# A change to a kernel

A Trainium2 kernel in Tile for eight cores. Each change is traced through the code before it is run; then its result is given, and at the end why.

## The reference

~~~python
import numpy as np
import jax
import jax.numpy as jnp
def _softmax(x, axis=-1):
    return jax.nn.softmax(x, axis=axis)
def _gelu(x):
    return jax.nn.gelu(x, approximate=True)
def _silu(x):
    return jax.nn.silu(x)
def _sigmoid(x):
    return jax.nn.sigmoid(x)
def _layernorm(x, axis=-1, eps=1e-05):
    m = jnp.mean(x, axis=axis, keepdims=True)
    v = jnp.var(x, axis=axis, keepdims=True)
    return (x - m) / jnp.sqrt(v + eps)
def _scatter_add(tgt, idx, src, axis=0):
    return tgt.at[idx].add(src)
def _segment_sum(src, seg, n):
    return jax.ops.segment_sum(src, seg, n)
kernel_name = 'mk_macaron_d1_jaxref_r4_2dcbd9'
def setup_float32(seed: int=0):
    np.random.seed(seed)
    _w = jnp.asarray
    def _L0_attn_setup():
        import jax, jax.numpy as jnp
        import numpy as np
        B, S, E, H, KVH = (2, 256, 512, 16, 4)
        D = E // H
        RATIO = H // KVH
        NEG = -1e+30
        EPS = 1e-08
        LAM_INIT = 0.8 - 0.6 * float(np.exp(-0.3 * 0))
        def _rope(t):
            d2 = t.shape[-1]
            theta = 1.0 / 10000.0 ** (jnp.arange(0, d2, 2, dtype=jnp.float32) / d2)
            ang = jnp.arange(t.shape[1], dtype=jnp.float32)[:, None] * theta[None, :]
            cos = jnp.cos(ang)[None, :, None, :]
            sin = jnp.sin(ang)[None, :, None, :]
            tr = t.reshape(*t.shape[:-1], d2 // 2, 2)
            re, im = (tr[..., 0], tr[..., 1])
            out = jnp.stack([re * cos - im * sin, re * sin + im * cos], axis=-1)
            return out.reshape(t.shape)
        key = jax.random.key(0)
        ks = jax.random.split(key, 10)
        sc = 0.02
        return {'x': jax.random.normal(ks[0], (B, S, E), jnp.float32), 'Wq': jax.random.normal(ks[1], (E, 2 * H * D), jnp.float32) * sc, 'Wk': jax.random.normal(ks[2], (E, 2 * KVH * D), jnp.float32) * sc, 'Wv': jax.random.normal(ks[3], (E, KVH * D), jnp.float32) * sc, 'Wo': jax.random.normal(ks[4], (E, E), jnp.float32) * sc, 'lq1': jax.random.normal(ks[5], (H, D), jnp.float32) * 0.1, 'lq2': jax.random.normal(ks[6], (H, D), jnp.float32) * 0.1, 'lk1': jax.random.normal(ks[7], (H, D), jnp.float32) * 0.1, 'lk2': jax.random.normal(ks[8], (H, D), jnp.float32) * 0.1, 'rms_w': jnp.ones((D,), jnp.float32)}
    _L0_attn_in = _L0_attn_setup()
    def _L0_ffn_setup():
        import jax, jax.numpy as jnp
        import numpy as np
        NUM_EXPERTS = 16
        C = 1.0
        key = jax.random.key(0)
        k1, k2, k3 = jax.random.split(key, 3)
        b, s, h = (4, 512, 512)
        return {'x': jax.random.normal(k1, (b, s, h), dtype=jnp.float32), 'router_w': jax.random.normal(k2, (h, NUM_EXPERTS), dtype=jnp.float32) * 0.02, 'router_b': jnp.zeros((NUM_EXPERTS,), dtype=jnp.float32), 'expert_w': jax.random.normal(k3, (h, h), dtype=jnp.float32) * 0.02, 'expert_b': jnp.zeros((h,), dtype=jnp.float32)}
    _L0_ffn_in = _L0_ffn_setup()
    _d = {'L0_attn_x': _L0_attn_in['x'], 'L0_attn_Wq': _L0_attn_in['Wq'], 'L0_attn_Wk': _L0_attn_in['Wk'], 'L0_attn_Wv': _L0_attn_in['Wv'], 'L0_attn_Wo': _L0_attn_in['Wo'], 'L0_attn_lq1': _L0_attn_in['lq1'], 'L0_attn_lq2': _L0_attn_in['lq2'], 'L0_attn_lk1': _L0_attn_in['lk1'], 'L0_attn_lk2': _L0_attn_in['lk2'], 'L0_attn_rms_w': _L0_attn_in['rms_w'], 'L0_ffn_router_w': _L0_ffn_in['router_w'], 'L0_ffn_router_b': _L0_ffn_in['router_b'], 'L0_ffn_expert_w': _L0_ffn_in['expert_w'], 'L0_ffn_expert_b': _L0_ffn_in['expert_b']}
    _x0 = _d['L0_attn_x']
    _d['L0_attn_x'] = jax.random.normal(jax.random.fold_in(jax.random.key(0), 1), (8, 512, 512), dtype=_x0.dtype)
    del _x0
    return _d
def reference_float32(L0_attn_x, L0_attn_Wq, L0_attn_Wk, L0_attn_Wv, L0_attn_Wo, L0_attn_lq1, L0_attn_lq2, L0_attn_lk1, L0_attn_lk2, L0_attn_rms_w, L0_ffn_router_w, L0_ffn_router_b, L0_ffn_expert_w, L0_ffn_expert_b):
    def _L0_attn_ref(x, Wq, Wk, Wv, Wo, lq1, lq2, lk1, lk2, rms_w):
        import jax, jax.numpy as jnp
        import numpy as np
        B, S, E, H, KVH = (2, 256, 512, 16, 4)
        D = E // H
        RATIO = H // KVH
        NEG = -1e+30
        EPS = 1e-08
        LAM_INIT = 0.8 - 0.6 * float(np.exp(-0.3 * 0))
        def _rope(t):
            d2 = t.shape[-1]
            theta = 1.0 / 10000.0 ** (jnp.arange(0, d2, 2, dtype=jnp.float32) / d2)
            ang = jnp.arange(t.shape[1], dtype=jnp.float32)[:, None] * theta[None, :]
            cos = jnp.cos(ang)[None, :, None, :]
            sin = jnp.sin(ang)[None, :, None, :]
            tr = t.reshape(*t.shape[:-1], d2 // 2, 2)
            re, im = (tr[..., 0], tr[..., 1])
            out = jnp.stack([re * cos - im * sin, re * sin + im * cos], axis=-1)
            return out.reshape(t.shape)
        b, s, _ = x.shape
        q = (x @ Wq).reshape(b, s, H, 2 * D)
        k = (x @ Wk).reshape(b, s, KVH, 2 * D)
        v = (x @ Wv).reshape(b, s, KVH, D)
        q = _rope(q)
        k = _rope(k)
        k = jnp.repeat(k, RATIO, axis=2)
        v = jnp.repeat(v, RATIO, axis=2)
        qd = q.reshape(b, s, H, 2, D)
        kd = k.reshape(b, s, H, 2, D)
        energy = jnp.einsum('bqhad,bkhad->bahqk', qd, kd)
        causal = jnp.triu(jnp.ones((s, s), dtype=bool), 1)
        energy = jnp.where(causal, NEG, energy)
        scores = jax.nn.softmax(energy / np.sqrt(D), axis=-1)
        lam = (jnp.exp(jnp.sum(lq1 * lk1, -1)) - jnp.exp(jnp.sum(lq2 * lk2, -1)) + LAM_INIT)[None, :, None, None]
        diff = scores[:, 0] - lam * scores[:, 1]
        diff = jnp.where(causal, NEG, diff)
        diff = jax.nn.softmax(diff, axis=-1)
        att = jnp.einsum('bhqv,bvhd->bqhd', diff, v)
        att = att * jax.lax.rsqrt(jnp.mean(att * att, axis=-1, keepdims=True) + EPS) * rms_w
        att = att * (1.0 - LAM_INIT)
        return att.reshape(b, s, E) @ Wo
    def _L0_ffn_ref(x, router_w, router_b, expert_w, expert_b):
        import jax, jax.numpy as jnp
        import numpy as np
        NUM_EXPERTS = 16
        C = 1.0
        b, s, h = x.shape
        bs = b * s
        k = min(int(bs * C / NUM_EXPERTS), bs)
        xf = x.reshape(bs, h)
        logits = xf @ router_w + router_b
        S = jax.nn.softmax(logits, axis=-1)
        G, idx = jax.lax.top_k(S.T, k)
        tokens = xf[idx]
        out = jnp.einsum('ekh,hd->ekd', tokens, expert_w) + expert_b
        weighted = G[..., None] * out
        y = jnp.zeros((bs, h), dtype=x.dtype).at[idx.reshape(-1)].add(weighted.reshape(-1, h))
        return y.reshape(b, s, h)
    x = L0_attn_x
    x = x + 0.5 * _L0_ffn_ref(_layernorm(x, axis=-1), L0_ffn_router_w, L0_ffn_router_b, L0_ffn_expert_w, L0_ffn_expert_b)
    x = x + _L0_attn_ref(_layernorm(x, axis=-1), L0_attn_Wq, L0_attn_Wk, L0_attn_Wv, L0_attn_Wo, L0_attn_lq1, L0_attn_lq2, L0_attn_lk1, L0_attn_lk2, L0_attn_rms_w)
    x = x + 0.5 * _L0_ffn_ref(_layernorm(x, axis=-1), L0_ffn_router_w, L0_ffn_router_b, L0_ffn_expert_w, L0_ffn_expert_b)
    return x
_drawn_inputs = setup_float32
def setup_float32(seed=0):
    import zlib
    import numpy as np
    out = dict(_drawn_inputs(seed))
    spreads = {'L0_attn_rms_w': (1.0, 0.2), 'L0_ffn_router_b': (0.0, 0.8), 'L0_ffn_expert_b': (0.0, 0.1)}
    factors = {'L0_attn_Wq': 8.0,
     'L0_attn_Wk': 8.0,
     'L0_attn_lq1': 8.0,
     'L0_attn_lq2': 8.0,
     'L0_attn_lk1': 8.0,
     'L0_attn_lk2': 8.0}
    for name, (base, spread) in spreads.items():
        noise = np.random.default_rng([zlib.crc32(name.encode()), seed]).standard_normal(out[name].shape)
        drawn = base * np.exp(spread * noise) if base else spread * noise
        out[name] = jnp.asarray(drawn.astype(out[name].dtype))
    for name, factor in factors.items():
        out[name] = (out[name] * factor).astype(out[name].dtype)
    return out
def setup_inputs():
    return {k: jnp.asarray(v).astype(jnp.bfloat16) for k, v in setup_float32(0).items()}
def reference(**inputs):
    out = reference_float32(**{k: v.astype(jnp.float32) for k, v in inputs.items()})
    return jax.tree.map(lambda v: v.astype(jnp.bfloat16), out)
~~~

## The kernel

This version passes the check below. Parts that the changes do not touch are left out, as marked.

~~~python
import contextlib
import numpy as np
import ml_dtypes
import concourse.tile as tile
import concourse.bass as bass
from concourse import mybir
F32 = mybir.dt.float32
F16 = mybir.dt.float16
BF16 = mybir.dt.bfloat16
I32 = mybir.dt.int32
ALU = mybir.AluOpType
ACTF = mybir.ActivationFunctionType
AX = mybir.AxisListType
B, S, E, H, KVH, D = 8, 512, 512, 16, 4, 32
NE = 16
LAM_INIT = 0.8 - 0.6 * float(np.exp(-0.3 * 0))
NEG = -1e30
RG = [list(range(8))]
def input_shard_spec():
    return {"L0_attn_x": (("core_a", "core_b", "hbm"), None, None)}
def _consts():
    p = np.arange(128)
# ... lines 23 to 32 stand in the diff
    for scale in (1.0,):
        for a in range(2):
            theta = (1.0 / 10000.0 ** (np.arange(0, 64, 2, dtype=np.float32) / 64)).astype(np.float32)
            th = theta[a * 16 + d // 2]
            ang = th[:, None] * tok[None, :]
            sign = np.where(d % 2 == 0, -1.0, 1.0)[:, None]
            tabs += [np.cos(ang) * scale, np.sin(ang) * sign * scale]
    rope = np.concatenate(tabs, axis=1).astype(np.float32)
    e_ = p // 64
    part = (p // 16) % 4
    thr = p % 16
    k16 = np.arange(16)
    selr = np.zeros((128, 256), np.float32)
    for r2 in range(2):
        for k in range(16):
            R, e = k // 2, k % 2
            selr[k, r2 * 128:(r2 + 1) * 128] = ((e_ == e) & (part * 2 + r2 == R))
    blk = (e_[:, None] == e_[None, :]).astype(np.float32)
    oht = (thr[:, None] == k16[None, :]).astype(np.float32)
    ohe = (e_[:, None] == np.arange(2)[None, :]).astype(np.float32)
    pick = np.zeros((128, 128), np.float32)
    pick[0, :] = 1
    pick[64, :] = 1
    lamsel = np.zeros((128, 128), np.float32)
    lamoh = np.zeros((128, 4), np.float32)
    for h in range(16):
# ... lines 59 to 65 stand in the diff
        ci[:, r] = thr.astype(np.int64) << (26 - 4 * r)
    return cb, rope, cf, ci, c16
def kernel(tc, ins, outs):
    nc = tc.nc
    out = outs[0]
    x_in = ins["L0_attn_x"]
    cb_np, rope_np, cf_np, ci_np, c16_np = _consts()
    cb_d = nc.inline_tensor(cb_np, name="kc_bf")
    rope_d = nc.inline_tensor(rope_np, name="kc_rope")
    cf_d = nc.inline_tensor(cf_np, name="kc_f32")
    ci_d = nc.inline_tensor(ci_np, name="kc_i32")
    c16_d = nc.inline_tensor(c16_np, name="kc_f16")
    pid = nc.sync.partition_id()
# ... lines 79 to 90 stand in the diff
            (nc.scalar if t % 2 else nc.sync).dma_start(out=x_sb[:, t, :], in_=x_in[0][128 * t:128 * t + 128, :])
        rw = P1.tile([128, 4, 16], BF16, name="rw")
        nc.scalar.dma_start(out=rw[:], in_=ins["L0_ffn_router_w"].rearrange("(c p) n -> p c n", p=128))
        rb = P1.tile([1, 16], BF16, name="rb")
        nc.scalar.dma_start(out=rb[:], in_=ins["L0_ffn_router_b"].rearrange("(o n) -> o n", o=1))
        cf = P1.tile([128, cf_np.shape[1]], F32, name="cf")
        nc.sync.dma_start(out=cf[:], in_=cf_d[:])
        be = P1.tile([1, 512], BF16, name="be")
        nc.scalar.dma_start(out=be[:], in_=ins["L0_ffn_expert_b"].rearrange("(o n) -> o n", o=1))
        We = P1.tile([128, 4, 512], BF16, name="We")
        nc.sync.dma_start(out=We[:], in_=ins["L0_ffn_expert_w"].rearrange("(c p) n -> p c n", p=128))
        ci = P1.tile([128, 8], I32, name="ci")
        nc.scalar.dma_start(out=ci[:], in_=ci_d[:])
        c16 = P1.tile([128, 16], F16, name="c16")
        nc.scalar.dma_start(out=c16[:], in_=c16_d[:])
        lq = P1.tile([16, 4, 32], BF16, name="lq")
        for i, nm in enumerate(["lq1", "lk1", "lq2", "lk2"]):
            nc.scalar.dma_start(out=lq[:, i, :], in_=ins["L0_attn_" + nm][:, :])
        Wk = P1.tile([128, 4, 256], BF16, name="Wk")
        nc.sync.dma_start(out=Wk[:], in_=ins["L0_attn_Wk"].rearrange("(c p) n -> p c n", p=128))
        Wq = P1.tile([128, 4, 1024], BF16, name="Wq")
        nc.sync.dma_start(out=Wq[:], in_=ins["L0_attn_Wq"].rearrange("(c p) n -> p c n", p=128))
        Wv = P1.tile([128, 4, 128], BF16, name="Wv")
        nc.sync.dma_start(out=Wv[:], in_=ins["L0_attn_Wv"].rearrange("(c p) n -> p c n", p=128))
        rope = P1.tile([128, 4, 512], F32, name="rope")
        nc.sync.dma_start(out=rope[:], in_=rope_d[:].rearrange("p (a n) -> p a n", a=4))
        Wo = P1.tile([128, 4, 512], BF16, name="Wo")
        rmsw = P1.tile([128, 1], BF16, name="rmsw")
        for g in range(4):
            nc.sync.dma_start(out=Wo[32 * g:32 * g + 32, :, :],
                              in_=ins["L0_attn_Wo"][128 * g:128 * g + 128, :].rearrange("(h d) n -> d h n", h=4))
            nc.sync.dma_start(out=rmsw[32 * g:32 * g + 32, :], in_=ins["L0_attn_rms_w"].rearrange("(d o) -> d o", o=1))
        ident = cb[:, 0:128]
# ... lines 124 to 129 stand in the diff
        pick = cf[:, 402:530]
        lamsel = cf[:, 530:658]
        lamoh = cf[:, 658:662]
        m32f = cf[:, 662:694]
        mhalf = cf[:, 694:758]
        state = {}
        def weight_prep():
            csr_ps = PM.tile([128, 16], F32, name="csr_ps", tag="mm")
            for c in range(4):
                nc.tensor.matmul(csr_ps[:], ones, rw[:, c, :], start=(c == 0), stop=(c == 3))
            rb_ps = PM.tile([128, 16], F32, name="rb_ps", tag="mm")
            nc.tensor.matmul(rb_ps[:], ones[0:1, :], rb[:], start=True, stop=True)
            csr = P1.tile([128, 16], F32, name="csr")
            nc.vector.tensor_scalar(out=csr[:], in0=csr_ps[:], scalar1=-1.0, scalar2=None, op0=ALU.mult)
            rbb = P1.tile([128, 16], F32, name="rbb")
            nc.vector.tensor_copy(rbb[:], rb_ps[:])
            state["csr"], state["rbb"] = csr, rbb
        def weight_prep2():
            ce_ps = PM.tile([128, 512], F32, name="ce_ps", tag="mm")
            for c in range(4):
                nc.tensor.matmul(ce_ps[:], ones, We[:, c, :], start=(c == 0), stop=(c == 3))
            Wec = P1.tile([128, 4, 512], BF16, name="Wec")
            for c in range(4):
                nc.vector.scalar_tensor_tensor(out=Wec[:, c, :], in0=ce_ps[:], scalar=-1.0 / 512, in1=We[:, c, :], op0=ALU.mult, op1=ALU.add)
            be_ps = PM.tile([128, 512], F32, name="be_ps", tag="mm")
            nc.tensor.matmul(be_ps[:], ones[0:1, :], be[:], start=True, stop=True)
            beh = P1.tile([128, 512], F32, name="beh")
            nc.scalar.mul(beh[:], be_ps[:], 0.5)
            state["Wec"], state["beh"] = Wec, beh
        def attn_prep():
            Wqp = P1.tile([128, 4, 2, 2, 4, 128], BF16, name="Wqp", tag="big")
            Wkp = P1.tile([128, 4, 2, 2, 128], BF16, name="Wkp")
            for c in range(4):
                for a in range(2):
# ... lines 164 to 168 left out
                    for w in range(2):
                        nc.scalar.copy(Wkp[:, c, 1, a, :].rearrange("p (g i w) -> p g i w", g=4, w=2)[:, :, :, w],
                                      Wkp[:, c, 0, a, :].rearrange("p (g i w) -> p g i w", g=4, w=2)[:, :, :, 1 - w])
                        nc.scalar.copy(Wqp[:, c, 1, a, :, :].rearrange("p h (i w) -> p (h i) w", w=2)[:, :, w],
                                      Wqp[:, c, 0, a, :, :].rearrange("p h (i w) -> p (h i) w", w=2)[:, :, 1 - w])
            ropek = P1.tile([128, 4, 512], F32, name="ropek")
            for i in range(4):
                nc.gpsimd.tensor_scalar(out=ropek[:, i, :], in0=rope[:, i, :], scalar1=float(1.0 / np.sqrt(D)), scalar2=None, op0=ALU.mult)
            rmsws = P1.tile([128, 1], F32, name="rmsws")
            nc.gpsimd.tensor_scalar(out=rmsws[:], in0=rmsw[:], scalar1=float(1.0 - LAM_INIT), scalar2=None, op0=ALU.mult)
            lp = W.tile([16, 2, 32], F32, name="lp")
            nc.gpsimd.tensor_mul(lp[:, 0, :], lq[:, 0, :], lq[:, 1, :])
            nc.gpsimd.tensor_mul(lp[:, 1, :], lq[:, 2, :], lq[:, 3, :])
            ls = W.tile([16, 2], F32, name="ls")
            nc.vector.tensor_reduce(out=ls[:], in_=lp[:], axis=AX.X, op=ALU.add)
            le = W.tile([16, 2], F32, name="le")
            nc.scalar.activation(le[:], ls[:], ACTF.Exp)
            lamh = W.tile([16, 1], F32, name="lamh")
            nc.vector.scalar_tensor_tensor(out=lamh[:], in0=le[:, 0:1], scalar=LAM_INIT, in1=le[:, 1:2], op0=ALU.add, op1=ALU.subtract)
            lamr = W.tile([16, 4], F32, name="lamr")
            nc.vector.tensor_scalar(out=lamr[:], in0=lamoh[0:16, :], scalar1=lamh[:], scalar2=None, op0=ALU.mult)
            lam_ps = PM.tile([128, 4], F32, name="lam_ps", tag="mm")
# ... lines 191 to 196 stand in the diff
        def stats(tag):
            st = P1.tile([128, 4, 6], F32, name="st" + tag)
            mv = P1.tile([128, 4, 2], F32, name="mv" + tag)
            ve = P1.tile([128, 4], F32, name="ve" + tag)
            rstd = P1.tile([128, 4], F32, name="rstd" + tag)
            def f(t, src):
                nc.vector.bn_stats(st[:, t, :], src)
                nc.vector.bn_aggr(mv[:, t, :], st[:, t, :])
                nc.gpsimd.tensor_scalar(out=ve[:, t:t + 1], in0=mv[:, t, 1:2], scalar1=1e-5, scalar2=None, op0=ALU.add)
                nc.gpsimd.tensor_tensor(out=rstd[:, t:t + 1], in0=ve[:, t:t + 1], in1=mhalf[:, 0:1], op=ALU.pow)
            return f, mv, rstd
        def transpose_tile(sb, dst, t, eng):
            tp = PM.tile([128, 4, 128], BF16, name="tp", tag="mm")
            for c in range(4):
                nc.tensor.transpose(tp[:, c, :], sb[:, c * 128:(c + 1) * 128], ident)
            if eng is nc.scalar:
                eng.copy(dst[:, :, t * 128:(t + 1) * 128], tp[:])
            else:
                eng.tensor_copy(dst[:, :, t * 128:(t + 1) * 128], tp[:])
        class FFN:
# ... lines 217 to 225 left out
            def pre(self, t, src, hi, lo, eng):
# ... lines 227 to 230 left out
                lg = PM.tile([128, 16], F32, name="lg", tag="mm")
                Ts = [self.hiT] + ([self.loT] if lo is not None else [])
                for i, T in enumerate(Ts):
                    for c in range(4):
                        nc.tensor.matmul(lg[:], T[:, c, t * 128:(t + 1) * 128], rw[:, c, :], start=(i == 0 and c == 0), stop=(i == len(Ts) - 1 and c == 3))
                l1 = W.tile([128, 16], F32, name="l1")
                nc.vector.scalar_tensor_tensor(out=l1[:], in0=state["csr"][:], scalar=self.mv[:, t, 0:1], in1=lg[:], op0=ALU.mult, op1=ALU.add)
                l2 = W.tile([128, 16], F32, name="l2")
                nc.vector.scalar_tensor_tensor(out=l2[:], in0=l1[:], scalar=self.rstd[:, t:t + 1], in1=state["rbb"][:], op0=ALU.mult, op1=ALU.add)
                mx = W.tile([128, 1], F32, name="lmx")
                nc.vector.tensor_reduce(out=mx[:], in_=l2[:], axis=AX.X, op=ALU.max, negate=True)
                ex = W.tile([128, 16], F32, name="lexp")
                sm = W.tile([128, 1], F32, name="lsm")
                nc.scalar.activation(ex[:], l2[:], ACTF.Exp, bias=mx[:], scale=1.0, accum_out=sm[:])
                rs = W.tile([128, 1], F32, name="lrs")
                nc.vector.reciprocal(rs[:], sm[:])
                nc.vector.tensor_scalar(out=self.Sx[:, t, :], in0=ex[:], scalar1=rs[:], scalar2=None, op0=ALU.mult)
                stp = PM.tile([16, 128], F32, name="stp", tag="mm")
                nc.tensor.transpose(stp[:], self.Sx[:, t, :], identf)
                nc.vector.tensor_copy(self.ST[:, t * 128:(t + 1) * 128], stp[:])
            def expert(self, t):
                nc.gpsimd.tensor_scalar(out=self.rh[:, t:t + 1], in0=self.rstd[:, t:t + 1], scalar1=0.5, scalar2=None, op0=ALU.mult)
                u = PM.tile([128, 512], F32, name="u", tag="mm")
                for c in range(4):
                    nc.tensor.matmul(u[:], self.hiT[:, c, t * 128:(t + 1) * 128], state["Wec"][:, c, :], start=(c == 0), stop=(c == 3))
                nc.scalar.activation(self.y[:, t, :], u[:], ACTF.Copy, scale=self.rh[:, t:t + 1])
                nc.gpsimd.tensor_tensor(out=self.y[:, t, :], in0=self.y[:, t, :], in1=state["beh"][:], op=ALU.add)
            def exchange(self):
                self.recv = P1.tile([16, 512], F32, name="recv" + self.tag)
                with tc.collective(replica_groups=RG, shared_outs=[self.recv[:]], sems=1) as cc:
                    (sem,) = cc.sems
                    inc = cc.remote_dma_broadcast_einops(self.recv[:], self.ST[:], remote_sem=sem, rearrange="R (S e) t -> S (R e) t")
# ... lines 263 to 274 stand in the diff
                thr_i = P1.tile([128, NR], I32, name="thr_i" + tag)
                bs_i = P1.tile([128, NR], I32, name="bs_i" + tag)
                nc.vector.memset(lo_i[:, 0:1], 0)
                for r in range(NR):
                    s = 26 - 4 * r
                    th = ci[:, 0:1] if r == 0 else thr_i[:, r:r + 1]
                    junk = P1.tile([128, 1024], BF16, name="junk")
                    cnt = W.tile([128, 1], F16, name="cnt")
                    nc.vector.tensor_scalar(out=junk[:], in0=vals, scalar1=th.bitcast(F32), scalar2=0.0,
                                            op0=ALU.is_ge, op1=ALU.add, accum_out=cnt[:])
                    if r + 1 < NR:
                        nc.vector.tensor_tensor(out=bs_i[:, r:r + 1], in0=lo_i[:, r:r + 1], in1=ci[:, r + 1:r + 2], op=ALU.bitwise_or)
                    tot = PM.tile([128, 16], F32, name="tot", tag="mm")
                    for e in range(2):
                        pe = slice(64 * e, 64 * e + 64)
                        nc.tensor.matmul(tot[pe, :], cnt[pe, 0:1].broadcast_to([64, 64]), c16[pe, :], start=True, stop=True)
                    j2 = W.tile([128, 16], F32, name="j2")
                    idx = W.tile([128, 1], F32, name="idx")
                    big = s >= 8
                    nc.vector.tensor_scalar(out=j2[:, 1:16], in0=tot[:, 1:16], scalar1=255.5, scalar2=float(2 ** 23 if big else 2 ** (23 - s)),
                                            op0=ALU.is_ge, op1=ALU.add, accum_out=idx[:])
                    o0, sc = (ALU.logical_shift_left, s) if big else (ALU.bitwise_and, 15 << s)
                    ib = idx[:].bitcast(I32)
# ... lines 298 to 300 left out
                tsel = W.tile([128, 2], F32, name="tsel")
                nc.vector.tensor_scalar(out=tsel[:], in0=ohe, scalar1=lo_i[:, NR:NR + 1].bitcast(F32), scalar2=None, op0=ALU.mult)
                tps = PM.tile([128, 2], F32, name="tps", tag="mm")
                nc.tensor.matmul(tps[:], pick, tsel[:], start=True, stop=True)
# ... lines 305 to 311 left out
                ge = W.tile([128, 4, 16], F32, name="ge")
                tb = tall[:].rearrange("p r e -> p (r e)").unsqueeze(1).broadcast_to([128, 4, 16])
                nc.vector.tensor_tensor(out=ge[:], in0=self.Sx[:], in1=tb, op=ALU.is_ge)
                nc.vector.tensor_tensor(out=ge[:], in0=ge[:], in1=self.Sx[:], op=ALU.mult)
                self.w = P1.tile([128, 4], F32, name="w" + tag)
                nc.vector.tensor_reduce(out=self.w[:], in_=ge[:], axis=AX.X, op=ALU.add)
# ... lines 318 to 323 left out
        attn_prep()
        for t in range(4):
            f1.expert(t)
        f1.select()
        x1 = P1.tile([128, 4, 512], F32, name="x1")
        sfa, mva, rstda = stats("at")
        xT = P1.tile([128, 4, 512], BF16, name="xT", tag="hiT")
        for t in range(4):
            nc.vector.scalar_tensor_tensor(out=x1[:, t, :], in0=f1.y[:, t, :], scalar=f1.w[:, t:t + 1], in1=x_sb[:, t, :], op0=ALU.mult, op1=ALU.add)
            sfa(t, x1[:, t, :])
            xn = W.tile([128, 512], BF16, name="xn")
            nc.vector.tensor_scalar(out=xn[:], in0=x1[:, t, :], scalar1=mva[:, t, 0:1], scalar2=rstda[:, t:t + 1], op0=ALU.subtract, op1=ALU.mult)
            transpose_tile(xn, xT, t, nc.scalar)
        qT = P1.tile([128, 2, 16, 4, 32], BF16, name="qT")
# ... lines 338 to 353 stand in the diff
        for a in range(2):
            for h in range(4):
                proj(lambda c, s: Wqp[:, c, s, a, h, :], a, rope, qT[:, a, :, h, :])
        for t in range(4):
            ps = PM.tile([128, 128], F32, name="pv", tag="mm")
            for c in range(4):
                nc.tensor.matmul(ps[:], xT[:, c, t * 128:(t + 1) * 128], Wv[:, c, :], start=(c == 0), stop=(c == 3))
# ... lines 361 to 393 stand in the diff
            nc.vector.reciprocal(rz[:], Z[:])
            d["c"] = c_ = W4.tile([128, 4], F32, name="cc_")
            zl = W4.tile([128, 4], F32, name="zl")
            nc.gpsimd.tensor_tensor(out=zl[:], in0=Z[:, :, 0], in1=lam[:], op=ALU.mult)
# ... lines 398 to 404 stand in the diff
            npad = nch * 128
# ... lines 406 to 419 stand in the diff
            for ch in range(nch):
                nc.tensor.transpose(dT[:, gi, ch, :], dn[:, ch * 128:(ch + 1) * 128], ident)
            if gi == 1:
                nc.scalar.activation(PT[:, :, 0:nch, :], dT[:, :, 0:nch, :], ACTF.Exp)
                for k in range(2):
                    gg = g - 1 + k
                    for ch in range(nch):
                        nc.tensor.matmul(d["att"][:, gg, :], PT[:, k, ch, :], vt[:, ch, gg, :], start=(ch == 0), stop=(ch == nch - 1))
        def s3(j):
            nc.vector.tensor_copy(att[:, j, :, :], J[j]["att"][:])
            del J[j]
            if j % 4 != 3:
                return
            t = j // 4
            av = att[:, 4 * t:4 * t + 4, :, :]
            sq = W.tile([128, 4, 4, 32], F32, name="sq")
            nc.gpsimd.tensor_tensor(out=sq[:], in0=av[:, :, :, 0:32], in1=av[:, :, :, 0:32], op=ALU.mult)
            ss = W.tile([128, 4, 4], F32, name="ss")
            nc.vector.tensor_reduce(out=ss[:], in_=sq[:], axis=AX.X, op=ALU.add)
            z2 = W.tile([128, 4, 4], F32, name="z2")
            nc.gpsimd.tensor_tensor(out=z2[:], in0=av[:, :, :, 32], in1=av[:, :, :, 32], op=ALU.mult)
            nc.vector.scalar_tensor_tensor(out=ss[:], in0=z2[:], scalar=1e-8 * 32, in1=ss[:], op0=ALU.mult, op1=ALU.add)
            nc.gpsimd.tensor_scalar(out=ss[:], in0=ss[:], scalar1=1.0 / 32, scalar2=None, op0=ALU.mult)
            nc.gpsimd.tensor_tensor(out=ss[:], in0=ss[:], in1=mhalf[:, 0:16].rearrange("p (a b) -> p a b", a=4), op=ALU.pow)
            an = W.tile([128, 4, 4, 32], BF16, name="an")
            nc.vector.tensor_tensor(out=an[:], in0=av[:, :, :, 0:32], in1=ss[:].unsqueeze(3).broadcast_to([128, 4, 4, 32]), op=ALU.mult)
            aT = PM.tile([128, 4, 4, 32], BF16, name="aT", tag="mm")
            for jj in range(4):
                nc.tensor.transpose(aT[:, jj, :, :].rearrange("p h q -> p (h q)"), an[:, jj, :, :].rearrange("p g d -> p (g d)"), ident)
            aTs = W.tile([128, 4, 4, 32], BF16, name="aTs")
            nc.vector.tensor_scalar(out=aTs[:].rearrange("p h j q -> p j h q"), in0=aT[:], scalar1=state["rmsws"][:], scalar2=None, op0=ALU.mult)
            op = PM.tile([128, 512], F32, name="op", tag="mm")
            for h in range(4):
                nc.tensor.matmul(op[:], aTs[:, h, :, :].rearrange("p j q -> p (j q)"), Wo[:, h, :], start=(h == 0), stop=(h == 3))
            nc.vector.tensor_tensor(out=x2[:, t, :], in0=op[:], in1=x1[:, t, :], op=ALU.add)
            hi = W.tile([128, 512], BF16, name="hi")
            nc.scalar.copy(hi[:], x2[:, t, :])
            lo = W.tile([128, 512], BF16, name="lo")
            nc.gpsimd.tensor_tensor(out=lo[:], in0=x2[:, t, :], in1=hi[:], op=ALU.subtract)
# ... lines 459 to 473 stand in the diff
        for t in range(4):
            nc.vector.scalar_tensor_tensor(out=x3[:, t, :], in0=f2.y[:, t, :], scalar=f2.w[:, t:t + 1], in1=x2[:, t, :], op0=ALU.mult, op1=ALU.add)
        every = P1.tile([128, 8, 2048], BF16, name="every", tag="big")
        with tc.collective(replica_groups=RG, shared_outs=[every[:]], sems=1) as cc:
            (sem,) = cc.sems
            inc = cc.remote_dma_broadcast_einops(every[:], x3[:].rearrange("p t e -> p (t e)"), remote_sem=sem, repeat="R p f -> S p R f")
            cc.wait_inc(sem, inc, acquire=[every[:]])
        with tc.If(pid == 0):
            for r in range(8):
                nc.sync.dma_start(out=out[r].rearrange("(t p) e -> p t e", p=128), in_=every[:, r, :].rearrange("p (t e) -> p t e", t=4))
~~~

## The check

Each version is built for the chip and then run in the instruction-level simulator with its race detector on. The run must end, and the outputs must be finite and agree with the reference within bounds. A version can fail by a data race, a semaphore race, a deadlock, NaN or inf, wrong values, a read of memory that it has not written, or a refusal by the build. The simulator fills memory that was never written with NaN and refuses most reads of bytes that still belong to an earlier tile. Tile gives a tile its slot at its first write; tiles of one tag take their slots in the order in which the code first writes them, while other ready work may be reordered; a deadlock over slots is found when the kernel is built. The race detector takes semaphore waits and drains, with what follows from them, as order. Queue order serves between TensorE's matmuls and transposes, except in the row-tile case below; on another engine it does not order a compute instruction's write after an earlier compute instruction's read, whatever the distance. It also counts as data races, when nothing orders them, two engines on one PSUM bank and 32-partition quadrant, reads included; two matmuls from different row tiles of one tiling mode into one bank and quadrant; and two Pool instructions in which different Q7 cores both read or both write the same 16 partitions, the cores being counted from each operand's start partition. A wait on an engine's compute instruction covers its earlier compute instructions. Most reads of SBUF or PSUM bytes last written under another tensor's name are refused, padding included.

## Change 1, to the kernel above

~~~diff
--- before.py
+++ after.py
@@ -23,10 +23,11 @@
     ident = np.eye(128, dtype=np.float32)
     sel32 = (p[:, None] % 32 == p[None, :] % 32).astype(np.float32)
     m32 = np.where(np.arange(32)[None, :] > (p[:, None] % 32), NEG, 0.0).astype(np.float32)
-    perm = np.zeros((128, 128), np.float32)
-    perm[p, p ^ 1] = 1.0
     ones = np.ones((128, 128), np.float32)
-    cb = np.concatenate([ident, ones, sel32, m32, perm], axis=1).astype(ml_dtypes.bfloat16)
+    mk = np.zeros((128, 4, 128), np.float32)
+    for jj in range(4):
+        mk[:, jj, :] = np.where(p[None, :] > 32 * jj + (p[:, None] % 32), NEG, 0.0)
+    cb = np.concatenate([ident, ones, sel32, m32, mk.reshape(128, 512)], axis=1).astype(ml_dtypes.bfloat16)
     d = p % 32
     tabs = []
     tok = np.arange(512, dtype=np.float32)
@@ -59,7 +60,7 @@
         lamsel[h, :] = (p // 32 == h % 4)
         lamoh[h, h // 4] = 1
     m32f = m32
-    cf = np.concatenate([ident, selr, oht, ohe, pick, lamsel, lamoh, m32f, np.full((128, 64), -0.5, np.float32)], axis=1).astype(np.float32)
+    cf = np.concatenate([ident, selr, oht, ohe, pick, lamsel, lamoh, m32f, np.full((128, 64), -0.5, np.float32), np.ones((128, 1), np.float32)], axis=1).astype(np.float32)
     c16 = oht.astype(np.float16)
     ci = np.zeros((128, 8), np.int32)
     for r in range(7):
@@ -79,12 +80,12 @@
     with contextlib.ExitStack() as es:
         P1 = es.enter_context(tc.sbuf_pool(name="persist", bufs=1))
         W = es.enter_context(tc.sbuf_pool(name="work", bufs=2))
-        WE = es.enter_context(tc.sbuf_pool(name="workee", bufs=8))
+        WE = es.enter_context(tc.sbuf_pool(name="workee", bufs=3))
         W4 = es.enter_context(tc.sbuf_pool(name="work4", bufs=4))
-        PE_ = es.enter_context(tc.psum_pool(name="pse", bufs=4))
+        PE_ = es.enter_context(tc.psum_pool(name="pse", bufs=2))
         PD = es.enter_context(tc.psum_pool(name="psd", bufs=2))
         PM = es.enter_context(tc.psum_pool(name="psm", bufs=2))
-        cb = P1.tile([128, 128 * 4 + 32], BF16, name="cb")
+        cb = P1.tile([128, cb_np.shape[1]], BF16, name="cb")
         nc.sync.dma_start(out=cb[:], in_=cb_d[:])
         x_sb = P1.tile([128, 4, 512], BF16, name="x_sb")
         for t in range(4):
@@ -124,6 +125,8 @@
         ones = cb[:, 128:256]
         sel32 = cb[:, 256:384]
         m32 = cb[:, 384:416]
+        mk = cb[:, 416:928].rearrange("p (j k) -> p j k", j=4)
+        onecol = cf[:, 758:759]
         identf = cf[:, 0:128]
         selr = cf[:, 128:384]
         ohe = cf[:, 400:402]
@@ -191,6 +194,10 @@
             nc.tensor.matmul(lam_ps[:], lamsel[0:16, :], lamr[:], start=True, stop=True)
             lam = P1.tile([128, 4], F32, name="lam")
             nc.vector.tensor_copy(lam[:], lam_ps[:])
+            lamc = P1.tile([128, 4, 2], F32, name="lamc")
+            nc.vector.memset(lamc[:], 1.0)
+            nc.vector.tensor_scalar(out=lamc[:, :, 1], in0=lam[:], scalar1=-1.0, scalar2=None, op0=ALU.mult)
+            state["lamc"] = lamc
             vt = P1.tile([128, 4, 4, 33], BF16, name="vt")
             nc.gpsimd.memset(vt[:], 1.0)
             state.update(Wqp=Wqp, Wkp=Wkp, ropek=ropek, rmsws=rmsws, lam=lam, vt=vt)
@@ -263,12 +270,13 @@
                     cc.wait_inc(sem, inc, acquire=[self.recv[:]])
             def select(self):
                 tag, recv = self.tag, self.recv
-                vps = [PE_.tile([128, 512], F32, name="vps%d" % i, tag="en") for i in range(2)]
+                vpt = PE_.tile([128, 2, 512], F32, name="vps", tag="en")
+                vps = [vpt[:, 0, :], vpt[:, 1, :]]
                 for r2 in range(2):
-                    nc.tensor.matmul(vps[r2][:], selr[0:16, r2 * 128:(r2 + 1) * 128], recv[:], start=True, stop=True)
+                    nc.tensor.matmul(vps[r2], selr[0:16, r2 * 128:(r2 + 1) * 128], recv[:], start=True, stop=True)
                 vals_t = P1.tile([128, 1024], F32, name="vals" + tag, tag="vals")
-                nc.vector.tensor_copy(vals_t[:, 0:512], vps[0][:])
-                nc.scalar.copy(vals_t[:, 512:1024], vps[1][:])
+                nc.vector.tensor_copy(vals_t[:, 0:512], vps[0])
+                nc.scalar.copy(vals_t[:, 512:1024], vps[1])
                 vals = vals_t[:]
                 NR = 7
                 lo_i = P1.tile([128, NR + 1], I32, name="lo_i" + tag)
@@ -338,16 +346,16 @@
         kT = P1.tile([128, 2, 512], BF16, name="kT")
         vt, Wqp, Wkp, lam = state["vt"], state["Wqp"], state["Wkp"], state["lam"]
         def proj(lhs, a, tab, dst):
-            ps = PE_.tile([128, 512], F32, name="pj", tag="en")
-            for c in range(4):
-                nc.tensor.matmul(ps[:], lhs(c, 0), xT[:, c, :], start=(c == 0), stop=(c == 3))
-            sw = PE_.tile([128, 512], F32, name="sw", tag="en")
-            for c in range(4):
-                nc.tensor.matmul(sw[:], lhs(c, 1), xT[:, c, :], start=(c == 0), stop=(c == 3))
+            pj = PE_.tile([128, 2, 512], F32, name="pj", tag="en")
+            ps, sw = pj[:, 0, :], pj[:, 1, :]
+            for c in range(4):
+                nc.tensor.matmul(ps, lhs(c, 0), xT[:, c, :], start=(c == 0), stop=(c == 3))
+            for c in range(4):
+                nc.tensor.matmul(sw, lhs(c, 1), xT[:, c, :], start=(c == 0), stop=(c == 3))
             t1 = W.tile([128, 512], F32, name="t1")
             t2 = W.tile([128, 512], F32, name="t2")
-            nc.vector.tensor_tensor(out=t1[:], in0=ps[:], in1=tab[:, 2 * a, :], op=ALU.mult)
-            nc.vector.tensor_tensor(out=t2[:], in0=sw[:], in1=tab[:, 2 * a + 1, :], op=ALU.mult)
+            nc.vector.tensor_tensor(out=t1[:], in0=ps, in1=tab[:, 2 * a, :], op=ALU.mult)
+            nc.vector.tensor_tensor(out=t2[:], in0=sw, in1=tab[:, 2 * a + 1, :], op=ALU.mult)
             nc.gpsimd.tensor_tensor(out=dst, in0=t1[:].rearrange("p (j q) -> p j q", q=32), in1=t2[:].rearrange("p (j q) -> p j q", q=32), op=ALU.add)
         for a in range(2):
             proj(lambda c, s: Wkp[:, c, s, a, :], a, state["ropek"], kT[:, a, :].rearrange("p (j q) -> p j q", q=32))
@@ -361,33 +369,97 @@
             nc.scalar.copy(vt[:, t, :, 0:32], ps[:].rearrange("p (g d) -> p g d", g=4))
         x2 = P1.tile([128, 4, 512], F32, name="x2", tag="Wq")
         att = P1.tile([128, 16, 4, 33], F32, name="att", tag="ropek")
+        Zall = P1.tile([128, 16, 4, 2], F32, name="Zall")
+        lamc = state["lamc"]
         f2 = FFN("f2")
         J = {}
-        def s1(j, g):
+        def s1(j, gs):
+            n = 32 * (j + 1)
+            k = len(gs)
+            sub = min(n, 64)
+            if gs[0] == 0:
+                J[j] = dict(nmx=W4.tile([128, 4, 2], F32, name="nmx"), ee=WE.tile([128, 4, 2, 512], BF16, name="ee"))
+            d = J[j]
+            ee = d["ee"]
+            en = PE_.tile([128, k, 2, 512 // k], F32, name="en", tag="en")
+            for i, g in enumerate(gs):
+                pg = slice(32 * g, 32 * g + 32)
+                for a in range(2):
+                    nc.tensor.matmul(en[:, i, a, 0:n], qT[pg, a, j, :, :].rearrange("p h q -> p (h q)"), kT[pg, a, 0:n], start=True, stop=False)
+                    nc.tensor.matmul(en[:, i, a, n - 32:n], sel32[pg, :], m32[pg, :], start=False, stop=True)
+            nc.vector.tensor_reduce(out=d["nmx"][:, gs[0]:gs[0] + k, :], in_=en[:, :, :, 0:sub], axis=AX.X, op=ALU.max, negate=True)
+            for i, g in enumerate(gs):
+                for a in range(2):
+                    nc.scalar.activation(ee[:, g, a, 0:n], en[:, i, a, 0:n], ACTF.Exp, bias=d["nmx"][:, g, a:a + 1], scale=1.0, accum_out=Zall[:, j, g, a:a + 1])
+        def small(j):
+            d = J[j]
+            ee = d["ee"]
+            rz = W4.tile([128, 4, 2], F32, name="rz")
+            nc.vector.reciprocal(rz[:], Zall[:, j, :, :])
+            nc.vector.tensor_tensor(out=rz[:], in0=lamc[:], in1=rz[:], op=ALU.mult)
+            r16 = W4.tile([128, 4, 2], BF16, name="r16")
+            nc.vector.tensor_copy(r16[:], rz[:])
+            es = W.tile([128, 4, 2, 32], F32, name="es")
+            nc.gpsimd.tensor_tensor(out=es[:], in0=ee[:, :, :, 0:32], in1=r16[:].unsqueeze(3).broadcast_to([128, 4, 2, 32]), op=ALU.mult)
+            d["dg"] = dg = W.tile([128, 3, 4, 128], BF16, name="dg")
+            for g in range(4):
+                for a in range(2):
+                    nc.vector.tensor_scalar(out=dg[:, a, g, :], in0=ident, scalar1=rz[:, g, a:a + 1], scalar2=None, op0=ALU.mult)
+            ds = W.tile([128, 4, 32], F32, name="ds")
+            nc.vector.tensor_tensor(out=ds[:], in0=es[:, :, 0, :], in1=es[:, :, 1, :], op=ALU.add)
+            if j == 0:
+                nc.vector.tensor_tensor(out=ds[:], in0=ds[:], in1=m32f.unsqueeze(1).broadcast_to([128, 4, 32]), op=ALU.add)
+            nM = W4.tile([128, 4], F32, name="nM")
+            nc.vector.tensor_reduce(out=nM[:], in_=ds[:], axis=AX.X, op=ALU.max, negate=True)
+            for g in range(4):
+                (nc.gpsimd if g % 2 else nc.vector).tensor_scalar(out=dg[:, 2, g, :], in0=ident, scalar1=nM[:, g:g + 1], scalar2=None, op0=ALU.mult)
+            d["att"] = PM.tile([128, 4, 33], F32, name="att_ps", tag="mm")
+        def s2(j, gs):
+            d = J[j]
+            n = 32 * (j + 1)
+            nch = (n + 127) // 128
+            k = len(gs)
+            ee, dg = d["ee"], d["dg"]
+            dT = PD.tile([128, k, 4 // k, 128], F32, name="dT", tag="dT")
+            PT = W4.tile([128, k, 4 // k, 128], BF16, name="PT")
+            for i, g in enumerate(gs):
+                for ch in range(nch):
+                    m = min(128, n - 128 * ch)
+                    o = dT[:, i, ch, :]
+                    nc.tensor.matmul(o, ones, dg[:, 2, g, :], start=True, stop=False)
+                    last = ch == nch - 1
+                    for a in range(2):
+                        nc.tensor.matmul(dT[0:m, i, ch, :], ee[:, g, a, 128 * ch:128 * ch + m], dg[:, a, g, :], start=False, stop=(a == 1 and not last))
+                    if last:
+                        nc.tensor.matmul(o, mk[:, j % 4, :], ident, start=False, stop=True)
+            nc.scalar.activation(PT[:, :, 0:nch, :], dT[:, :, 0:nch, :], ACTF.Exp)
+            for i, g in enumerate(gs):
+                for ch in range(nch):
+                    m = min(128, n - 128 * ch)
+                    nc.tensor.matmul(d["att"][:, g, :], PT[0:m, i, ch, :], vt[0:m, ch, g, :], start=(ch == 0), stop=(ch == nch - 1))
+        def units(j):
+            k = 2 if j < 8 else 1
+            return [list(range(g, g + k)) for g in range(0, 4, k)]
+        def slow1(j, g):
             n = 32 * (j + 1)
             if g == 0:
                 J[j] = dict(nmx=W4.tile([128, 4, 2], F32, name="nmx"), Z=W4.tile([128, 4, 2], F32, name="Z"), ee=[])
             d = J[j]
             pg = slice(32 * g, 32 * g + 32)
-            ee = WE.tile([128, 2, 512], BF16, name="ee")
-            if j < 8:
-                en = PE_.tile([128, 2, 256], F32, name="en2", tag="en")
-                tiles = [en[:, 0, 0:n], en[:, 1, 0:n]]
-            else:
-                tiles = [PE_.tile([128, 512], F32, name="en1", tag="en")[:, 0:n] for a in range(2)]
+            if g == 0:
+                d["eej"] = WE.tile([128, 4, 2, 512], BF16, name="ee")
+            ee = d["eej"][:, g]
+            en = PE_.tile([128, 2, 512], F32, name="en", tag="en")
+            tiles = [en[:, 0, 0:n], en[:, 1, 0:n]]
             for a in range(2):
                 nc.tensor.matmul(tiles[a], qT[pg, a, j, :, :].rearrange("p h q -> p (h q)"), kT[pg, a, 0:n], start=True, stop=False)
                 nc.tensor.matmul(tiles[a][:, n - 32:n], sel32[pg, :], m32[pg, :], start=False, stop=True)
-            if j < 8:
-                nc.vector.tensor_reduce(out=d["nmx"][:, g, :], in_=en[:, :, 0:n], axis=AX.X, op=ALU.max, negate=True)
-            else:
-                for a in range(2):
-                    nc.vector.tensor_reduce(out=d["nmx"][:, g, a:a + 1], in_=tiles[a], axis=AX.X, op=ALU.max, negate=True)
+            nc.vector.tensor_reduce(out=d["nmx"][:, g, :], in_=en[:, :, 0:n], axis=AX.X, op=ALU.max, negate=True)
             for a in range(2):
                 nc.scalar.activation(ee[:, a, 0:n], tiles[a], ACTF.Exp, bias=d["nmx"][:, g, a:a + 1], scale=1.0, accum_out=d["Z"][:, g, a:a + 1])
             nc.gpsimd.tensor_tensor(out=ee[:, 0, n - 32:n], in0=ee[:, 0, n - 32:n], in1=m32f, op=ALU.add)
             d["ee"].append(ee)
-        def small(j):
+        def slow_small(j):
             d = J[j]
             Z = d["Z"]
             d["rz"] = rz = W4.tile([128, 4, 2], F32, name="rz")
@@ -398,7 +470,7 @@
             nc.gpsimd.tensor_tensor(out=c_[:], in0=zl[:], in1=rz[:, :, 1], op=ALU.mult)
             d["M"] = W4.tile([128, 4], F32, name="M")
             d["att"] = PM.tile([128, 4, 33], F32, name="att_ps", tag="mm")
-        def s2(j, g):
+        def slow2(j, g):
             d = J[j]
             n = 32 * (j + 1)
             nch = (n + 127) // 128
@@ -406,14 +478,14 @@
             gi = g % 2
             if gi == 0:
                 d["dT"] = PD.tile([128, 2, 4, 128], BF16, name="dT", tag="dT")
-                d["PT"] = W.tile([128, 2, 4, 128], BF16, name="PT")
+                d["PT"] = W.tile([128, 2, 4, 128], BF16, name="PTs", tag="dg")
             dT, PT, ee, M, rz = d["dT"], d["PT"], d["ee"][g], d["M"], d["rz"]
-            dd = W4.tile([128, 512], BF16, name="dd")
-            e1c = W4.tile([128, 512], BF16, name="e1c")
+            dd = W.tile([128, 512], BF16, name="dd", tag="t1")
+            e1c = W.tile([128, 512], BF16, name="e1c", tag="t2")
             (nc.gpsimd if j < 8 else nc.vector).tensor_scalar(out=e1c[:, 0:n], in0=ee[:, 1, 0:n], scalar1=d["c"][:, g:g + 1], scalar2=None, op0=ALU.mult)
-            nc.vector.tensor_tensor_reduce(out=dd[:, 0:n], in0=ee[:, 0, 0:n], in1=e1c[:, 0:n], scale=1.0, scalar=-3e38,
-                                           op0=ALU.subtract, op1=ALU.max, accum_out=M[:, g:g + 1])
-            dn = W4.tile([128, 512], BF16, name="dn")
+            nc.vector.tensor_tensor(out=dd[:, 0:n], in0=ee[:, 0, 0:n], in1=e1c[:, 0:n], op=ALU.subtract)
+            nc.vector.tensor_reduce(out=M[:, g:g + 1], in_=dd[:, 0:n], axis=AX.X, op=ALU.max)
+            dn = W.tile([128, 512], BF16, name="dn", tag="sq")
             if npad > n:
                 nc.gpsimd.memset(dn[:, n:npad], NEG)
             nc.vector.tensor_scalar(out=dn[:, 0:n], in0=dd[:, 0:n], scalar1=M[:, g:g + 1], scalar2=rz[:, g, 0:1], op0=ALU.subtract, op1=ALU.mult)
@@ -459,15 +531,48 @@
             f2.pre(t, x2[:, t, :], hi, lo, nc.any)
             f2.expert(t)
         for j in range(17):
-            for g in range(4):
-                if j < 16:
-                    s1(j, g)
-                if j > 0:
-                    s2(j - 1, g)
+            u1 = units(j) if j < 16 else []
+            u2 = units(j - 1) if j > 0 else []
+            for i in range(max(len(u1), len(u2))):
+                if i < len(u1):
+                    s1(j, u1[i])
+                if i < len(u2):
+                    s2(j - 1, u2[i])
             if j > 0:
                 s3(j - 1)
             if j < 16:
                 small(j)
+        ok1 = W.tile([128, 128], F32, name="ok1")
+        zf = Zall[:].rearrange("p a b c -> p (a b c)")
+        nc.vector.tensor_scalar(out=ok1[:], in0=zf, scalar1=1e-30, scalar2=None, op0=ALU.is_ge)
+        okc = W.tile([128, 2], F32, name="okc")
+        nc.vector.tensor_scalar(out=zf, in0=zf, scalar1=1e30, scalar2=None, op0=ALU.is_le)
+        nc.vector.tensor_tensor(out=ok1[:], in0=ok1[:], in1=zf, op=ALU.mult)
+        nc.vector.tensor_reduce(out=okc[:, 0:1], in_=ok1[:], axis=AX.X, op=ALU.add)
+        z2v = att[:, :, :, 32]
+        ok2 = W.tile([128, 2, 16, 4], F32, name="ok2")
+        nc.vector.tensor_scalar(out=ok2[:, 0], in0=z2v, scalar1=1e-15, scalar2=None, op0=ALU.is_ge)
+        nc.vector.tensor_scalar(out=ok2[:, 1], in0=z2v, scalar1=1e16, scalar2=None, op0=ALU.is_le)
+        nc.vector.tensor_tensor(out=ok2[:, 0], in0=ok2[:, 0], in1=ok2[:, 1], op=ALU.mult)
+        nc.vector.tensor_reduce(out=okc[:, 1:2], in_=ok2[:, 0], axis=AX.XY, op=ALU.add)
+        okp = PM.tile([1, 2], F32, name="okp", tag="mm")
+        nc.tensor.matmul(okp[:], onecol, okc[:], start=True, stop=True)
+        oks = W.tile([1, 1], F32, name="oks")
+        nc.vector.tensor_reduce(out=oks[:], in_=okp[:], axis=AX.X, op=ALU.add)
+        bad = W.tile([1, 1], I32, name="bad")
+        nc.vector.tensor_scalar(out=bad[:], in0=oks[:], scalar1=float(128 * 192) - 0.5, scalar2=None, op0=ALU.is_lt)
+        badr = nc.values_load(bad[:], min_val=0, max_val=1)
+        with tc.If(badr == 1):
+            for j in range(17):
+                for g in range(4):
+                    if j < 16:
+                        slow1(j, g)
+                    if j > 0:
+                        slow2(j - 1, g)
+                if j > 0:
+                    s3(j - 1)
+                if j < 16:
+                    slow_small(j)
         f2.exchange()
         f2.select()
         x3 = P1.tile([128, 4, 512], BF16, name="x3", tag="x_sb")
~~~

### Trace

1. Hunks in order.
- `_consts`: `perm` leaves `cb`; `mk` (4×128 columns) enters at 416:928. `cf` gains a ones column at 758.
- Pools: WE 8→3 slots, PE_ 4→2 slots.
- Views `mk` and `onecol`; new `lamc` [128,4,2].
- `select` and `proj`: two tag-"en" tiles become one two-bank tile.
- `s1`/`small`/`s2`: new fast path, with maxima taken over a subset of keys, `Zall`, the diagonal tile `dg`, and fp32 `dT`.
- The old path becomes `slow1`/`slow_small`/`slow2`, with tags "t1", "t2", "sq", "dg".
- Main loop over `units(j)`, then `ok1`/`ok2`/`bad`, and `tc.If(badr == 1)` around the slow path.

2. Constants. ident 128 + ones 128 + sel32 128 + m32 32 = 416, so `cb[:, 416:928]` is the new 512 columns. cf: 128+256+16+2+128+128+4+32+64 = 758, so `onecol` is column 758. The `cb` tile now takes its width from `cb_np.shape[1]` = 928, so no column is left unloaded.

3. PSUM space. `en` is k·2·(512/k)·4 = 4096 B, two banks, in 2 slots: 4 banks. `dT` is 4·128·4 = 2048 B in 2 slots: 2 banks. PM takes 2. The total is 8, exactly full. `vpt` and `pj` are also 4096 B, and each half is one bank, so the vector and scalar reads in `select` touch different banks.

4. SBUF growth. WE goes from 8·2048 to 3·8192 B (+8 KiB). `dg` adds 2·3072 B, `es` 2·1024, and `ds`, `ok1`, `ok2` 2·512 each; `dd`, `e1c`, `dn` leave W4 (−12 KiB). The net is a few KiB and the full total cannot be formed; small growth.

5. Could row tiles collide in `en`? For j=0, gs=[0,1], `en[:, i, a, :]` strides i by 2·256·4 = 2048 B, so g=0 and g=1 have a bank each. For j=8, k=1, each a has a bank and one g writes both. For j=7, n=256 fills the 256 columns exactly. A slot changes g only after its readers release it. No bank sees two row tiles unordered.

6. Accumulation flags. In bank i, a=0 runs start then the mask matmul, and only then does a=1 start. The Trainium skill's PSUM page says `first_mm` clears written bits over the bank's quadrants and leaves data; a=0 has nothing left to add. In `dT` each (i, ch) group also completes before the next start, and the ones matmul covers all 128 partitions before `dT[0:m, ...]` adds. `att` groups finish g by g.

7. Fast algebra. `ones` against diag(nM) gives nM[q] on every key row. `ee` chunk as stationary against diag(rz·lamc) gives s0 − lam·s1 transposed. `mk.T @ ident` puts NEG where key > 32·(j%4) + q%32. For j=0, m=32, rows 32..127 hold nM plus NEG and Exp gives 0; PT[0:32] alone is read. For j=4, nch=2, m=128 then 32, within the 2 chunks of k=2. For j=15, nch=4 and k=1. Shapes agree.

8. Slots. `ee` for j is first written in `s1(j)` and last read in `s2(j)` one trip later; 3 slots suffice. `dg` lives from `small(j)` to `s2(j)`, with 2 slots. `att_ps` is first written in `s2`, after the preceding `s3` has finished with tag "mm", leaving one slot for others. In the slow path `PTs` spans two g, and "t1"/"t2"/"sq" are scratch. No cyclic wait appears.

9. Can the first Exp overflow? `sub = min(n, 64)` limits the maximum to 64 keys, all valid for j≥2. Scaled energies have a spread near 13 (Wq, Wk times 8). Later keys may exceed the subset maximum by perhaps 4 spreads, about 52; fp32 overflows near 88. Possible only in a far tail.

10. Can the second Exp overflow? nM comes from `ee[:, :, :, 0:32]` only, so for j≥1 it is the maximum over the first 32 keys. True diff is s0 − lam·s1. If lam is positive, diff is at most 1 and the subset maximum is near 0, since some of 32 peaked scores are tiny. If lam = −L, diff reaches about L at the peak key, while the first 32 keys may hold almost none of s1. The exponent is then about L.

11. How large is L? lq and lk entries spread 0.8, so the sum over 32 products spreads about 0.64·√32 ≈ 3.6. lam = e^a − e^b + 0.2. L above 88 needs b above about 4.5, 1.24 spreads: near one head in ten. Over 16 heads at least one is likely (roughly 0.84). For such a head, a late query whose s1 peaks beyond key 31 gives `ACTF.Exp` an argument above 88: inf in `PT`, then inf in `att_ps` and column 32 of `att`.

12. Does the guard close it? `ok2` demands 1e-15 ≤ z ≤ 1e16, so an inf sets `bad` and the If reruns the slow path, which takes full maxima and rewrites `att`, x2 and f2's tiles. The final output can therefore be sound. But the guard stands after `s3`: there sq and z2 are inf, `pow` −0.5 gives 0, and `an` = inf·0 is NaN, which passes into `op`, x2 and `f2.pre`. The guard repairs the result, and does not prevent the values on the way.

13. Guard count: 128 + 64 = 192 per partition, times 128 = 24576, against 24575.5. `okc` has both columns written; `okp` [1,2] is fp32. A finite good run leaves `bad` 0.

14. Precision: bf16 `dg` scales a whole row by at most about 0.4 %, and rounding of nM is common to a query and cancels in the normalisation. No gross error while exponents are moderate.

15. Forecast. Structure, banks, flags and slots hold. The one serious exposure is the subset maximum of step 10: with a strongly negative lam the unguarded Exp gives inf, and `s3` turns it into NaN, before the fallback. It depends on the drawn lam, which cannot be computed here, and on whether transient values count; the check names inf and NaN as failures. NaN or inf is the likeliest first failure.

Verdict before the run: it produces NaN or inf (chance of passing: 40 in 100).

### Result

The version produced NaN or inf.

~~~text
concourse.bass_interp.WorkerFailure: Worker process crashed during simulation: 1 (exit code 1), 2 (exit code 1), 3 (exit code 1), 4 (exit code 1), 5 (exit code 1), 6 (exit code 1), 7 (exit code 1), 8 (exit code 1)
Worker 1 raised bass_rust.NonfiniteError: dt.float32@dT_929_set:[[512, 128], [256, 2], [1, 128]]_acted has 11 nonfinite elements, 0.0335693359375%
(The other workers' errors are in this exception's `raised`, and on stderr.)
~~~

## Trying a fix

Step 10 of the trace found this. `dT_929_set` with [256, 2] and [1, 128] is the second Exp at nch = 1, so j < 4; 11 of 32768 results overflow. `nM` covers keys 0 to 31; a repair must cover every allowed key.

~~~diff
--- before.py
+++ after.py
@@ -400,16 +400,18 @@
             r16 = W4.tile([128, 4, 2], BF16, name="r16")
             nc.vector.tensor_copy(r16[:], rz[:])
-            es = W.tile([128, 4, 2, 32], F32, name="es")
-            nc.gpsimd.tensor_tensor(out=es[:], in0=ee[:, :, :, 0:32], in1=r16[:].unsqueeze(3).broadcast_to([128, 4, 2, 32]), op=ALU.mult)
+            nc.vector.tensor_copy(rz[:], r16[:])
             d["dg"] = dg = W.tile([128, 3, 4, 128], BF16, name="dg")
             for g in range(4):
                 for a in range(2):
                     nc.vector.tensor_scalar(out=dg[:, a, g, :], in0=ident, scalar1=rz[:, g, a:a + 1], scalar2=None, op0=ALU.mult)
-            ds = W.tile([128, 4, 32], F32, name="ds")
-            nc.vector.tensor_tensor(out=ds[:], in0=es[:, :, 0, :], in1=es[:, :, 1, :], op=ALU.add)
-            if j == 0:
-                nc.vector.tensor_tensor(out=ds[:], in0=ds[:], in1=m32f.unsqueeze(1).broadcast_to([128, 4, 32]), op=ALU.add)
+            n = 32 * (j + 1)
             nM = W4.tile([128, 4], F32, name="nM")
-            nc.vector.tensor_reduce(out=nM[:], in_=ds[:], axis=AX.X, op=ALU.max, negate=True)
+            for g in range(4):
+                e1r = W.tile([128, 512], F32, name="e1r", tag="t1")
+                nc.gpsimd.tensor_scalar(out=e1r[:, 0:n], in0=ee[:, g, 1, 0:n], scalar1=rz[:, g, 1:2], scalar2=None, op0=ALU.mult)
+                ds = W.tile([128, 512], F32, name="ds", tag="t2")
+                nc.vector.scalar_tensor_tensor(out=ds[:, 0:n], in0=ee[:, g, 0, 0:n], scalar=rz[:, g, 0:1], in1=e1r[:, 0:n], op0=ALU.mult, op1=ALU.add)
+                nc.vector.tensor_tensor(out=ds[:, n - 32:n], in0=ds[:, n - 32:n], in1=m32f, op=ALU.add)
+                nc.vector.tensor_reduce(out=nM[:, g:g + 1], in_=ds[:, 0:n], axis=AX.X, op=ALU.max, negate=True)
             for g in range(4):
                 (nc.gpsimd if g % 2 else nc.vector).tensor_scalar(out=dg[:, 2, g, :], in0=ident, scalar1=nM[:, g:g + 1], scalar2=None, op0=ALU.mult)
~~~

The maximum now covers all n keys with the last 32 masked, and uses the factors that `dg` holds, so the second Exp sees at most the bfloat16 rounding of `nM`. The scratch reuses tags "t1" and "t2" at their present size, and `es` goes. Open risks are the 64-key maximum of the first Exp at larger j, an extreme lam that makes that rounding large, and later stages that the first failure hid. Chance of passing: 72 in 100.

The patched version passed the check.

The pass bears out the second Exp as the fault; the patched version was not run on a chip. The patch cures it and gives up the 32-key subset of the second maximum. "a repair must cover every allowed key" is too strong: an upper bound on the omitted scores would also do. The first Exp still takes its maximum from `sub` keys at j ≥ 2, the other place to bound.

## Why change 1 failed

The rule is that the result of an activation may not be inf or NaN, even on the way; it comes from the check and the message. Before the change, M was taken over all `n` keys by `tensor_tensor_reduce`. That lam is negative enough is likely, not printed. On a chip no check stops the run at the inf: by the code, column 32 of `att` would exceed 1e16, `ok2` would set `bad`, and the slow path would rewrite the results (not run).

The trace in hindsight. The forecast was right. Step 10 decided it, with step 11's size of lam. Recounted: 0.64·√32 = 3.62, 4.5/3.62 = 1.24, and 1 − 0.893^16 = 0.84. The result settles the doubt in step 15 whether transient values count: the run stopped at the Exp itself, so the NaN of step 12 in `s3` was not reached and the guard not run. Step 9's overflow in the first Exp is not what the message names; the patched version still takes both halves from `sub` keys and passed. Step 11 rested on the drawn lam, which is not printed.

To carry over. When a softmax shift is taken from a subset of keys, bound the exponent for the omitted keys under every sign of each coefficient, here a negative lam. A fallback that runs later does not satisfy a check that stops at the first inf.
